# Backward pass between the two layers: four-slot z staging in the idle H and HD buffers, new semaphores for it, and an earlier state store

A Trainium2 kernel in raw Bass, reviewed for correctness before it was run.

## The reference

~~~python
import numpy as np
import jax
import jax.numpy as jnp
def _softmax(x, axis=-1):
    return jax.nn.softmax(x, axis=axis)
def _gelu(x):
    return jax.nn.gelu(x, approximate=True)
def _silu(x):
    return jax.nn.silu(x)
def _sigmoid(x):
    return jax.nn.sigmoid(x)
def _layernorm(x, axis=-1, eps=1e-05):
    m = jnp.mean(x, axis=axis, keepdims=True)
    v = jnp.var(x, axis=axis, keepdims=True)
    return (x - m) / jnp.sqrt(v + eps)
def _scatter_add(tgt, idx, src, axis=0):
    return tgt.at[idx].add(src)
def _segment_sum(src, seg, n):
    return jax.ops.segment_sum(src, seg, n)
kernel_name = 'mk_gnn_preln_d1_gnn_r64_4ef14d'
def setup_inputs(seed: int=0):
    np.random.seed(seed)
    _w = jnp.asarray
    def _rec_inputs():
        import jax
        import jax.numpy as jnp
        _gk = jax.random.key(seed)
        x = -0.000202 + 1 * jax.random.normal(jax.random.fold_in(_gk, 1), (100000, 64), jnp.float32)
        src = jax.random.randint(jax.random.fold_in(_gk, 2), (50000,), 0, 100000, jnp.int32)
        dst = jax.random.randint(jax.random.fold_in(_gk, 3), (50000,), 0, 100000, jnp.int32)
        _o = jnp.argsort(dst, stable=True)
        src = src[_o]
        dst = dst[_o]
        edge_attr_32 = 0.000189758 + 1.00013 * jax.random.normal(jax.random.fold_in(_gk, 11), (50000, 32), jnp.float32)
        return (x, src, dst, edge_attr_32)
    x, src, dst, edge_attr_32 = _rec_inputs()
    def _L0_gnn_setup():
        import jax, jax.numpy as jnp
        import numpy as np
        N_NODES = 100000
        N_EDGES = 25000
        D_IN = 64
        D_LAT = 64
        D_EDGE = 32
        N_ACT = 64
        NEG_SLOPE = 0.2
        def _leaky(x):
            return jnp.where(x > 0, x, NEG_SLOPE * x)
        def _gatv2(x, src, dst, eattr, W, b, We, att, bias, n_nodes):
            xl = x @ W + b
            m = _leaky(xl[src] + xl[dst] + eattr @ We)
            logits = m @ att
            mx = jax.ops.segment_max(logits, dst, num_segments=n_nodes)
            e = jnp.exp(logits - mx[dst])
            denom = jax.ops.segment_sum(e, dst, num_segments=n_nodes)
            alpha = e / denom[dst]
            out = jax.ops.segment_sum(xl[src] * alpha[:, None], dst, num_segments=n_nodes)
            return out + bias
        key = jax.random.key(seed)
        ks = jax.random.split(key, 13)
        s = 0.05
        x = jax.random.normal(ks[0], (N_NODES, D_IN), dtype=jnp.float32)
        edge_index = jax.random.randint(ks[1], (2, N_EDGES), 0, N_NODES, dtype=jnp.int32)
        edge_attr = jax.random.normal(ks[2], (N_EDGES, D_EDGE), dtype=jnp.float32)
        return {'x': x, 'edge_index': edge_index, 'edge_attr': edge_attr, 'W1': jax.random.normal(ks[3], (D_IN, D_LAT), dtype=jnp.float32) * s, 'b1': jax.random.normal(ks[4], (D_LAT,), dtype=jnp.float32) * s, 'We1': jax.random.normal(ks[5], (D_EDGE, D_LAT), dtype=jnp.float32) * s, 'att1': jax.random.normal(ks[6], (D_LAT,), dtype=jnp.float32) * s, 'bias1': jax.random.normal(ks[7], (D_LAT,), dtype=jnp.float32) * s, 'W2': jax.random.normal(ks[8], (D_LAT, N_ACT), dtype=jnp.float32) * s, 'b2': jax.random.normal(ks[9], (N_ACT,), dtype=jnp.float32) * s, 'We2': jax.random.normal(ks[10], (D_EDGE, N_ACT), dtype=jnp.float32) * s, 'att2': jax.random.normal(ks[11], (N_ACT,), dtype=jnp.float32) * s, 'bias2': jax.random.normal(ks[12], (N_ACT,), dtype=jnp.float32) * s}
    _L0_gnn_all = _L0_gnn_setup()
    _L0_gnn_in = {k: v for k, v in _L0_gnn_all.items() if k in ('W1', 'b1', 'We1', 'att1', 'bias1', 'W2', 'b2', 'We2', 'att2', 'bias2')}
    del _L0_gnn_all
    return {'x': x, 'src': src, 'dst': dst, 'edge_attr_32': edge_attr_32, 'L0_gnn_W1': _L0_gnn_in['W1'], 'L0_gnn_b1': _L0_gnn_in['b1'], 'L0_gnn_We1': _L0_gnn_in['We1'], 'L0_gnn_att1': _L0_gnn_in['att1'], 'L0_gnn_bias1': _L0_gnn_in['bias1'], 'L0_gnn_W2': _L0_gnn_in['W2'], 'L0_gnn_b2': _L0_gnn_in['b2'], 'L0_gnn_We2': _L0_gnn_in['We2'], 'L0_gnn_att2': _L0_gnn_in['att2'], 'L0_gnn_bias2': _L0_gnn_in['bias2']}
def reference(x, src, dst, edge_attr_32, L0_gnn_W1, L0_gnn_b1, L0_gnn_We1, L0_gnn_att1, L0_gnn_bias1, L0_gnn_W2, L0_gnn_b2, L0_gnn_We2, L0_gnn_att2, L0_gnn_bias2):
    import jax
    import jax.numpy as jnp
    def _L0_gnn_ref(x, edge_index, edge_attr, W1, b1, We1, att1, bias1, W2, b2, We2, att2, bias2):
        import jax, jax.numpy as jnp
        import numpy as np
        N_NODES = 100000
        N_EDGES = 25000
        D_IN = 64
        D_LAT = 64
        D_EDGE = 32
        N_ACT = 64
        NEG_SLOPE = 0.2
        def _leaky(x):
            return jnp.where(x > 0, x, NEG_SLOPE * x)
        def _gatv2(x, src, dst, eattr, W, b, We, att, bias, n_nodes):
            xl = x @ W + b
            m = _leaky(xl[src] + xl[dst] + eattr @ We)
            logits = m @ att
            mx = jax.ops.segment_max(logits, dst, num_segments=n_nodes)
            e = jnp.exp(logits - mx[dst])
            denom = jax.ops.segment_sum(e, dst, num_segments=n_nodes)
            alpha = e / denom[dst]
            out = jax.ops.segment_sum(xl[src] * alpha[:, None], dst, num_segments=n_nodes)
            return out + bias
        n = x.shape[0]
        src, dst = (edge_index[0], edge_index[1])
        deg = jax.ops.segment_sum(jnp.ones_like(dst, dtype=edge_attr.dtype), dst, num_segments=n)
        loop_attr = jax.ops.segment_sum(edge_attr, dst, num_segments=n) / jnp.maximum(deg, 1.0)[:, None]
        ar = jnp.arange(n, dtype=src.dtype)
        src_a = jnp.concatenate([src, ar])
        dst_a = jnp.concatenate([dst, ar])
        ea_a = jnp.concatenate([edge_attr, loop_attr], axis=0)
        h = _gatv2(x, src_a, dst_a, ea_a, W1, b1, We1, att1, bias1, n)
        action_logits = _gatv2(h, src_a, dst_a, ea_a, W2, b2, We2, att2, bias2, n)
        return action_logits
    edge_index = jnp.stack([src, dst])
    h = jnp.maximum(_layernorm(x, axis=-1), 0.0)
    x = x + _L0_gnn_ref(h, edge_index, edge_attr_32, L0_gnn_W1, L0_gnn_b1, L0_gnn_We1, L0_gnn_att1, L0_gnn_bias1, L0_gnn_W2, L0_gnn_b2, L0_gnn_We2, L0_gnn_att2, L0_gnn_bias2)
    return x
_drawn_inputs = setup_inputs
def setup_inputs(seed=0):
    import zlib
    import numpy as np
    out = dict(_drawn_inputs(seed))
    spreads = {}
    factors = {'edge_attr_32': 22.176,
     'L0_gnn_We1': 40.426,
     'L0_gnn_att1': 31.553,
     'L0_gnn_We2': 21.696,
     'L0_gnn_att2': 24.158}
    for name, (base, spread) in spreads.items():
        noise = np.random.default_rng([zlib.crc32(name.encode()), seed]).standard_normal(out[name].shape)
        drawn = base * np.exp(spread * noise) if base else spread * noise
        out[name] = jnp.asarray(drawn.astype(out[name].dtype))
    for name, factor in factors.items():
        out[name] = (out[name] * factor).astype(out[name].dtype)
    return out
~~~

## The kernel before

This version passed the check below.

Parts that the change does not touch are left out, as marked.

~~~python
from contextlib import ExitStack
from itertools import chain
import concourse.bass as bass
from concourse import mybir
F32 = mybir.dt.float32
I32 = mybir.dt.int32
BF16 = mybir.dt.bfloat16
ALU = mybir.AluOpType
ACT = mybir.ActivationFunctionType
AX_X = mybir.AxisListType.X
P = 128
T = 8
D = 64
DE = 32
W = D + DE
NEG_SLOPE = 0.2
EPS = 1e-5
FAR = -1e30
SKIP = 200000.0
RSQRT_MAGIC = float(0x5F3759DF)
LN_STEPS = 19
SM_STEPS = 7
AG_STEPS = 11
AT_STEPS = 4
def gnn_kernel(nc, x, src, dst, ea, W1, b1, We1, att1, bias1, W2, b2, We2, att2, bias2, out):
    N = x.shape[0]
    E = src.shape[0]
    C = -(-E // (P * T)) * T
    U = C // T
    EP = P * C
    ROWS = E - (P - 1) * C
    DB = P * T
    NDB = -(-N // DB)
    TAILP = (N - (NDB - 1) * DB) // T
    assert 0 < ROWS <= C and NDB == 2 * U and (N - (NDB - 1) * DB) % T == 0 and U % 2 == 1
    AHEAD = 4
    F = T * D
    ea_pad = nc.dram_tensor("ea_pad", (EP, DE), F32, kind="Internal").ap()
    z_tab = nc.dram_tensor("z_tab", (N, D), F32, kind="Internal").ap()
    st_all = nc.dram_tensor("st_all", (U * P, W * T), F32, kind="Internal").ap()
    xd_all = nc.dram_tensor("xd_all", (U * P, F), F32, kind="Internal").ap()
    el_all = nc.dram_tensor("el_all", (U * P, F), F32, kind="Internal").ap()
    z_all = nc.dram_tensor("z_all", (U * P * T, D), F32, kind="Internal").ap()
    zd_all = nc.dram_tensor("zd_all", (U * P, F), F32, kind="Internal").ap()
    dst_pad = nc.dram_tensor("dst_pad", (1, EP), I32, kind="Internal").ap()
    ends_sorted = nc.dram_tensor("ends_sorted", (EP, 2), I32, kind="Internal").ap()
    ea_sorted = nc.dram_tensor("ea_sorted", (EP, DE), F32, kind="Internal").ap()
    z_blk = z_all.rearrange("(u p t) d -> (u p) (t d)", p=P, t=T)
    ea_cols = ea_pad.rearrange("(p c) f -> p (c f)", p=P)
    with ExitStack() as ctx:
        def sb(name, shape, dt=F32):
            return ctx.enter_context(nc.sbuf_tensor(name, shape, dt))
        def ps(name, shape):
            return ctx.enter_context(nc.psum_tensor(name, shape, F32))
        def sem(name):
            return ctx.enter_context(nc.semaphore(name))
        src_i = sb("src_i", [P, C], I32)
        dst_i = sb("dst_i", [P, C], I32)
        gat_i = sb("gat_i", [P, U, 2, T], I32)
        sca_i = sb("sca_i", [P, C], I32)
        dext = sb("dext", [P, C + 2])
        edge_i = sb("edge_i", [P, 2], I32)
        same = sb("same", [P, C + 1])
        lastm = sb("lastm", [P, C])
        notlast = sb("notlast", [P, C])
        far = sb("far", [P, C])
# ... lines 67 to 84 left out
        G = T // 2
# ... lines 86 to 109 left out
        X = sb("X", [P, 2, 2 * T, D])
        XD = sb("XD", [P, 4, 2 * T, D])
        H = sb("H", [P, 2, 2 * T, D])
        HD = sb("HD", [P, 2, 2 * T, D])
        EA = sb("EA", [P, 2, T, DE])
        LA = sb("LA", [P, 2, T, DE])
        ST = sb("ST", [P, 2, W, T])
        H1 = sb("H1", [P, 2, T, D])
        ZE = sb("ZE", [P, 2, F])
        TD = sb("TD", [P, 2, 2, F])
        OD = sb("OD", [P, 2, 2 * T, D])
        EL = sb("EL", [P, 2, F])
        DX = sb("DX", [P, 2, 4 * T])
        EX = sb("EX", [P, 2, 4 * T])
# ... lines 124 to 132 left out
        V = sb("V", [P, W, T])
        RM = sb("RM", [P, W, T])
# ... lines 135 to 143 left out
        earlier, lower = (tile.rearrange("p a b d -> p (a b d)")[:, 0:G * C].rearrange("p (g c) -> p g c", g=G)
                          for tile in (H[:, :, :, :], HD[:, :, :, :]))
        HB = sb("HB", [P, W * T])
        HS = sb("HS", [P, W + 2])
        TS = sb("TS", [P, W + 2])
# ... lines 149 to 156 left out
        OT = sb("OT", [P, P + 1])
        QT = sb("QT", [P, P])
        CS = sb("CS", [P, P])
        loopm = sb("loopm", [P, DE])
        hht = sb("hht", [P, P])
        lpt = sb("lpt", [DE, P])
        srz = sb("srz", [D, 2, P])
        fixv = sb("fixv", [P, 2, D])
        fixt = sb("fixt", [D, P])
        zfix = sb("zfix", [P, D])
        tailc = sb("tailc", [P, D])
        ZD = sb("ZD", [P, 2, T, D])
        XR = sb("XR", [P, 2, T, D])
        ZL = sb("ZL", [P, 2, T, D])
        ZB = sb("ZB", [P, 2, T, D])
        ZS = [X[:, i // 2, i % 2 * T:(i % 2 + 1) * T, :] for i in range(4)]
        OE = [HD[:, i // 2, i % 2 * T:(i % 2 + 1) * T, :] for i in range(4)]
        gidx4 = [gidx[:, i // 2, i % 2 * T:(i % 2 + 1) * T] for i in range(4)]
        names = {}
        class Sems:
            def __getitem__(self, name):
                if name not in names:
                    names[name] = sem(name)
                return names[name]
        s = Sems()
        def turns(eng, first, peeled, end, body, by=2):
            for t in range(first, first + peeled):
                body(t, t % by)
            t0 = first + peeled
# ... lines 186 to 191 left out
        def known(k, n):
            return not isinstance(k, int) or k >= n
        def gathered(k, r):
            return (k - r) // 2 * (32 * T) + 32 * T if isinstance(k, int) else (k - r) * (16 * T) + 32 * T
        def scattered(k, r):
            return (k - r) // 2 * (16 * T) + 16 * T if isinstance(k, int) else (k - r) * (8 * T) + 16 * T
        def dma_uses(k, r, n=16, ring=2):
            return (k - r) // ring * n + n if isinstance(k, int) else (k - r) * (n // ring) + n
        def by_four(k, r):
            return dma_uses(k, r, 16 * T, 4)
        def wait(eng, signal, value, went_on):
            eng.wait_ge(signal, value)
            if not isinstance(value, int):
                eng.sem_inc(went_on, 1)
        block = ctx.enter_context(nc.Block())
        @block.sync
        def _(sp):
# ... lines 209 to 222 left out
            sp.dma_start(ea_pad[E:EP, :].rearrange("(a b) f -> a (b f)", a=16),
                         ZB[0:16, 0, :, :].rearrange("p t d -> p (t d)")[:, 0:padr // 16 * DE]).then_inc(s["ea_padded"], 16)
            for g in range(2):
                q = slice(g * D, (g + 1) * D)
# ... lines 227 to 278 left out
            def load_edge_features(k, r):
                if not known(k, 2):
                    wait(sp, s["ea_padded"], 32, s["sp_went_on"])
                else:
                    wait(sp, s["ea_turned"], k - 1, s["sp_went_on"])
                    wait(sp, s["attr_step"], (k - 1) * AT_STEPS, s["sp_went_on"])
                sp.dma_start(EA[:, r, :, :].rearrange("p t f -> p (t f)"),
                             ea_cols[:, bass.ds(k * (T * DE), T * DE)]).then_inc(s[f"ea_in{r}"], 16)
            def store_z_dense(k, r):
                wait(sp, s["z_dense_ready"], k + 1, s["sp_went_on"])
                n0 = k * (2 * DB)
                for b in range(2):
                    if isinstance(k, int) and k == U - 1 and b == 1:
                        sp.dma_start(z_tab[n0 + DB:N, :].rearrange("(p t) d -> p (t d)", p=TAILP),
                                     TD[0:TAILP, r, b, :]).then_inc(s[f"z_dense_saved{r}"], 16)
                    else:
                        sp.dma_start(z_tab[bass.ds(n0 + b * DB, DB), :].rearrange("(p t) d -> p (t d)", p=P),
                                     TD[:, r, b, :]).then_inc(s[f"z_dense_saved{r}"], 16)
            def store_out_dense(k, r):
                wait(sp, s["out_dense_done"], k + 1, s["sp_went_on"])
                n0 = k * (2 * DB)
                for b in range(2):
                    if isinstance(k, int) and k == U - 1 and b == 1:
                        sp.dma_start(out[n0 + DB:N, :].rearrange("(p t) d -> p t d", p=TAILP),
                                     OD[0:TAILP, r, T:2 * T, :]).then_inc(s[f"out_dense_saved{r}"], 16)
                    else:
                        sp.dma_start(out[bass.ds(n0 + b * DB, DB), :].rearrange("(p t) d -> p t d", p=P),
                                     OD[:, r, b * T:(b + 1) * T, :]).then_inc(s[f"out_dense_saved{r}"], 16)
            def turn(k, r4):
                r = r4 % 2
                late = isinstance(k, int) and k >= U
                if not late:
                    wait(sp, s[f"gathered{r}"], gathered(k, r), s["sp_went_on"])
                    sp.dma_start(xd_all[bass.ds(k * P, P), :],
                                 X[:, r, T:2 * T, :].rearrange("p t d -> p (t d)")).then_inc(s[f"xd_saved{r}"], 16)
                if known(k, 2) and not (late and k - 2 >= U):
                    wait(sp, s["h1_ready"], k - 1, s["sp_went_on"])
                    sp.dma_start(st_all[bass.ds((k - 2) * P, P), 0:F],
                                 ST[:, r, 0:D, :].rearrange("p f t -> p (f t)")).then_inc(s[f"state_saved{r}"], 16)
                    store_out_dense(k - 2, r)
                if not isinstance(k, int) or k + 1 < U:
                    load_edge_features(k + 1, 1 - r)
                if not isinstance(k, int) or k + 2 < U:
                    load_dense(k + 2, (r4 + 2) % 4)
                if not late:
                    wait(sp, s["attr_step"], k * AT_STEPS + 3, s["sp_went_on"])
                    sp.dma_start(st_all[bass.ds(k * P, P), F:W * T],
                                 ST[:, r, D:W, :].rearrange("p f t -> p (f t)")).then_inc(s[f"sums_saved{r}"], 16)
                if known(k, 3):
                    wait(sp, s["z_edge_ready"], k - 2, s["sp_went_on"])
                    sp.dma_start(z_blk[bass.ds((k - 3) * P, P), :], ZE[:, 1 - r, :]).then_inc(s[f"z_edge_saved{1 - r}"], 16)
                if not late:
                    wait(sp, s["el_ready"], k + 1, s["sp_went_on"])
                    sp.dma_start(el_all[bass.ds(k * P, P), :], EL[:, r, :]).then_inc(s[f"el_saved{r}"], 16)
                if known(k, 1) and not (late and k - 1 >= U):
                    store_z_dense(k - 1, 1 - r)
            load_dense(0, 0)
            load_edge_features(0, 0)
            load_dense(1, 1)
            turns(sp, 0, 4, U - 3, turn, 4)
            def load_ahead(n):
                wait(sp, s[f"z_edge_saved{n % 2}"], dma_uses(n, n % 2), s["sp_went_on"])
                if n >= 2:
                    wait(sp, s[f"z_scattered{n % 2}"], scattered(n - 2, n % 2), s["sp_went_on"])
                sp.dma_start(ZL[:, n % 2, :, :].rearrange("p t d -> p (t d)"),
                             z_blk[n * P:(n + 1) * P, :]).then_inc(s[f"z_back{n % 2}"], 16)
            for n in range(2):
                load_ahead(n)
            for k in range(U - 3, U + 3):
                turn(k, k % 4)
            for n in range(2, AHEAD):
                load_ahead(n)
            wait(sp, s["z_patched"], 16, s["sp_went_on"])
            def turn2(k, r):
                u = (U - 1) - k
                if not isinstance(k, int) or k - 2 < U - AHEAD:
                    wait(sp, s[f"z_scattered{r}"], scattered(k + (AHEAD - 2), r), s["sp_went_on"])
                if known(k, 2):
                    wait(sp, s["zd_ready"], k - 1, s["sp_went_on"])
                sp.dma_start(ZL[:, r, :, :].rearrange("p t d -> p (t d)"),
                             z_blk[bass.ds(u * P, P), :]).then_inc(s[f"z_back{r}"], 16)
                if known(k, 1):
                    store_zd(k - 1, 1 - r)
            def store_zd(k, r):
                u = (U - 1) - k
                wait(sp, s["zd_ready"], k + 1, s["sp_went_on"])
                sp.dma_start(zd_all[bass.ds(u * P, P), :],
                             ZB[:, r, :, :].rearrange("p t d -> p (t d)")).then_inc(s[f"zd_saved{r}"], 16)
            turns(sp, 0, 3, U - AHEAD + 2, turn2)
            for k in range(U - AHEAD + 2, U):
                turn2(k, k % 2)
            store_zd(U - 1, 0)
            for r in range(2):
                wait(sp, s[f"zd_saved{r}"], 16 * ((U + 1 - r) // 2), s["sp_went_on"])
                wait(sp, s[f"xd_saved{r}"], 16 * ((U + 1 - r) // 2), s["sp_went_on"])
                wait(sp, s[f"el_saved{r}"], 16 * ((U + 1 - r) // 2), s["sp_went_on"])
            def turn3(k, r):
                if known(k, 2):
                    wait(sp, s["agg2_done"], k - 1, s["sp_went_on"])
                    wait(sp, s["rows2_done"], k - 1, s["sp_went_on"])
                sp.dma_start(ZD[:, r, :, :].rearrange("p t d -> p (t d)"),
                             zd_all[bass.ds(k * P, P), :]).then_inc(s[f"dst2_in{r}"], 16)
                sp.dma_start(XR[:, r, :, :].rearrange("p t d -> p (t d)"),
# ... lines 382 to 385 left out
            def store_st(k, r):
                wait(sp, s["agg2_done"], k + 1, s["sp_went_on"])
                sp.dma_start(st_all[bass.ds(k * P, P), 0:F],
                             ST[:, r, 0:D, :].rearrange("p f t -> p (f t)")).then_inc(s[f"state2_saved{r}"], 16)
            turns(sp, 0, 3, U, turn3)
            store_st(U - 1, 0)
            for r in range(2):
# ... lines 393 to 396 left out
        def _(pool):
# ... lines 398 to 403 left out
            pool.iota(iota_p[:, :], pattern=[[0, 1]], base=0, channel_multiplier=1,
                      allow_small_or_imprecise_dtypes=True).then_inc(s["iotas"], 1)
            def gather(to, table, index, signal):
                pool.indirect_dma_start(out=to, out_offset=None, in_=table,
                                        in_offset=bass.IndirectOffsetOnAxis(ap=index, axis=0)).then_inc(signal, 16)
            def scatter(table, index, frm, signal, limit):
                pool.indirect_dma_start(out=table, out_offset=bass.IndirectOffsetOnAxis(ap=index, axis=0), in_=frm,
                                        in_offset=None, bounds_check=limit, oob_is_err=False).then_inc(signal, 16)
            wait(pool, s["flag_ready"], 1, s["pool_went_on"])
            with pool.If(pool.value_load(flag[0:1, 0:1]) > 0):
                wait(pool, s["ranked"], 1, s["pool_went_on"])
                pool.sem_inc(s["sort_slot_free"], 1)
                with pool.Fori(0, U) as u:
                    pool.tensor_copy(sidx[:, 0, :], sca_i[:, bass.ds(u * T, T)]).then_inc(s["sort_staged"], 1)
                    pool.tensor_copy(ends[:, :, 0], src_i[:, bass.ds(u * T, T)]).then_inc(s["sort_staged"], 1)
                    pool.tensor_copy(ends[:, :, 1], dst_i[:, bass.ds(u * T, T)]).then_inc(s["sort_staged"], 1)
                    wait(pool, s["sort_staged"], u * 3 + 3, s["pool_went_on"])
                    wait(pool, s["sort_ea_in"], u * 16 + 16, s["pool_went_on"])
                    for t in range(T):
                        scatter(ends_sorted, sidx[:, 0, t:t + 1], ends[:, t, :], s["sort_scattered"], EP - 1)
                        scatter(ea_sorted, sidx[:, 0, t:t + 1], EA[:, 0, t, :], s["sort_scattered"], EP - 1)
                    wait(pool, s["sort_scattered"], u * (32 * T) + 32 * T, s["pool_went_on"])
                    pool.sem_inc(s["sort_slot_free"], 1)
            def turn(k, r):
                if known(k, 2):
                    wait(pool, s["stats_read"], k - 1, s["pool_went_on"])
                    wait(pool, s["edges_step"], (k - 1) * 4, s["pool_went_on"])
                    wait(pool, s[f"xd_saved{r}"], dma_uses(k - 2, r), s["pool_went_on"])
                wait(pool, s["gidx_ready"], k + 1, s["pool_went_on"])
                for t in range(2 * T):
                    gather(X[:, r, t, :], x, gidx[:, r, t:t + 1], s[f"gathered{r}"])
            turns(pool, 0, 5, U, lambda k, r4: turn(k, r4 % 2), 4)
            def put_z(n, r, index):
                wait(pool, s[f"z_back{r}"], dma_uses(n, r), s["pool_went_on"])
                for t in range(T):
                    scatter(z_tab, index[:, t:t + 1], ZL[:, r, t, :], s[f"z_scattered{r}"], N - 1)
            wait(pool, s["head_idx"], 1, s["pool_went_on"])
            gather(xh[:, :], x, smi[:, 1:2], s["node_in"])
            for r in range(2):
                wait(pool, s[f"state_saved{r}"], 16 * ((U + 1 - r) // 2), s["pool_went_on"])
                wait(pool, s[f"sums_saved{r}"], 16 * ((U + 1 - r) // 2), s["pool_went_on"])
            gather(HB[:, :], st_all, smi[:, 0:1], s["head_in"])
            for r in range(2):
                wait(pool, s[f"z_dense_saved{r}"], 32 * ((U + 1 - r) // 2), s["pool_went_on"])
            for n in range(AHEAD):
                put_z(n, n % 2, sca_i[:, n * T:(n + 1) * T])
            for r in range(2):
                wait(pool, s[f"z_edge_saved{r}"], 16 * ((U + 1 - r) // 2), s["pool_went_on"])
            wait(pool, s["zfix_ready"], 1, s["pool_went_on"])
            scatter(z_all, smi[:, 3:4], zfix[:, :], s["z_patched"], U * P * T - 1)
            scatter(z_tab, smi[:, 2:3], zfix[:, :], s["z_fixed"], N - 1)
            wait(pool, s["z_fixed"], 16, s["pool_went_on"])
            for r in range(2):
                wait(pool, s[f"z_scattered{r}"], 16 * T * (AHEAD // 2), s["pool_went_on"])
            gather(tailc[:, :], z_tab, smi[:, 4:5], s["tail_in"])
            gather(zh[:, :], z_tab, smi[:, 1:2], s["zh_in"])
            def turn2(k, r4):
                wait(pool, s["sidx_ready"], k + 1, s["pool_went_on"])
                put_z(k + AHEAD, r4 % 2, sidx[:, r4 % 2, :])
            turns(pool, 0, 5, U - AHEAD, turn2, 4)
            for r in range(2):
                wait(pool, s[f"z_scattered{r}"], 16 * T * ((U + 1 - r) // 2), s["pool_went_on"])
                wait(pool, s[f"out_dense_saved{r}"], 32 * ((U + 1 - r) // 2), s["pool_went_on"])
            wait(pool, s["tail_in"], 16, s["pool_went_on"])
            def fetch(k, r):
                if known(k, 4):
                    wait(pool, s["agg2_done"], k - 3, s["pool_went_on"])
                    wait(pool, s["rows2_done"], k - 3, s["pool_went_on"])
                wait(pool, s["gidx_ready"], k + (U + 1), s["pool_went_on"])
                for t in range(T):
                    gather(ZS[r][:, t, :], z_tab, gidx4[r][:, t:t + 1], s[f"src2_in{r}"])
            def put(k, r):
                wait(pool, s["sidx_ready"], k + (U - AHEAD + 1), s["pool_went_on"])
                wait(pool, s["agg2_done"], k + 1, s["pool_went_on"])
                for t in range(T):
                    scatter(out, sidx[:, r, t:t + 1], OE[r][:, t, :], s[f"out_scattered{r}"], N - 1)
            def turn3(k, r):
                fetch(k, r)
                if known(k, 4):
                    put(k - 4, r)
            turns(pool, 0, 5, U, turn3, 4)
            for k in range(U - 4, U - 2):
                put(k, k % 4)
# ... lines 487 to 491 left out
            wait(pool, s["outfix_ready"], 1, s["pool_went_on"])
            scatter(out, smi[:, 2:3], zfix[:, :], s["out_fixed"], N - 1)
            for r in range(4):
                wait(pool, s[f"out_scattered{r}"], 16 * T * ((U + 3 - r) // 4), s["pool_went_on"])
# ... lines 496 to 501 left out
        links = {}
        def bc(ap, n):
            return ap.unsqueeze(2).to_broadcast([P, ap.shape[1], n])
        def weave(*chains):
# ... lines 506 to 510 left out
        def softmax_logits(dve, k, q, n):
            a = bass.ds(k * T, T)
            m = m_all[:, bass.ds(k * T + 1, T)]
            L = pL[:, q * 2 * T:q * 2 * T + T]
# ... lines 515 to 531 left out
        def aggregate(dve, k, q, n, hs, hd, relu, before_state):
# ... lines 533 to 539 left out
            if relu:
                dve.scalar_tensor_tensor(out=V[:, 0:D, :].rearrange("p f t -> p t f"), in0=hs, scalar=0.0,
                                         in1=bc(ex[1], D), op0=ALU.max, op1=ALU.mult).then_inc(step, 1)
            else:
                dve.tensor_tensor(V[:, 0:D, :].rearrange("p f t -> p t f"), hs, bc(ex[1], D), ALU.mult
# ... lines 545 to 574 left out
            else:
                dve.tensor_tensor(tmpf[:, 1, :, :], hd, bc(fin[:, 3, :], D), ALU.mult).then_inc(step, 1)
            yield
            dve.wait_ge(step, base + 11)
        @block.vector
        def _(dve):
# ... lines 581 to 613 left out
            with dve.If(dve.value_load(flag[0:1, 0:1]) > 0):
# ... lines 615 to 621 left out
                with dve.Fori(0, P) as i:
                    wait(dve, s["other_in"], i * 16 + 16, s["dve_went_on"])
                    dve.tensor_copy(other[:, :], other_i[:, :]).then_inc(s["other_ready"], 1)
                    wait(dve, s["other_ready"], i + 1, s["dve_went_on"])
                    with dve.Fori(0, C // G) as u:
                        a = bass.ds(u * G, G)
                        mine = dext[:, bass.ds(u * G + 1, G)]
                        done = (i * (C // G) + u) * 5
                        dve.tensor_tensor(earlier[:, :, :], iota_c[:, :].unsqueeze(1).to_broadcast([P, G, C]),
                                          bc(place[:, a], C), ALU.is_lt).then_inc(s["rank_step"], 1)
                        dve.tensor_tensor(lower[:, :, :], other[:, :].unsqueeze(1).to_broadcast([P, G, C]),
                                          bc(mine, C), ALU.subtract).then_inc(s["rank_step"], 1)
                        wait(dve, s["rank_step"], done + 2, s["dve_went_on"])
                        dve.tensor_tensor(lower[:, :, :], lower[:, :, :], earlier[:, :, :], ALU.is_lt
                                          ).then_inc(s["rank_step"], 1)
                        wait(dve, s["rank_step"], done + 3, s["dve_went_on"])
                        dve.tensor_reduce(lowers[:, :], lower[:, :, :], AX_X, ALU.add).then_inc(s["rank_step"], 1)
                        wait(dve, s["rank_step"], done + 4, s["dve_went_on"])
                        dve.tensor_tensor(rank[:, a], rank[:, a], lowers[:, :], ALU.add).then_inc(s["rank_step"], 1)
                        wait(dve, s["rank_step"], done + 5, s["dve_went_on"])
                    dve.tensor_scalar(place[:, :], place[:, :], -float(C), None, ALU.add).then_inc(s["placed"], 1)
                    wait(dve, s["placed"], i + 1, s["dve_went_on"])
                    dve.sem_inc(s["other_free"], 1)
                tell(dve.tensor_copy(sca_i[:, :], rank[:, :]))
# ... lines 646 to 732 left out
            def edge_attrs(k, r):
# ... lines 734 to 755 left out
                dve.tensor_tensor(LA[:, r, :, :], ST[:, r, D:W, :].rearrange("p f t -> p t f"),
                                  bc(rcnt[:, bass.ds(k * T, T)], DE), ALU.mult).then_inc(step, 1)
                yield
            def row_stats(k, r, r4):
# ... lines 760 to 815 left out
            def edge_rows(k, r):
                if known(k, 2):
                    dve.wait_ge(s["hd_turned"], k - 1)
                for side in range(2):
# ... lines 820 to 822 left out
                    base = k * 4 + side * 2
                    dve.tensor_tensor(h, X[:, r, c, :], bc(meanb[:, r, c], D), ALU.subtract).then_inc(step, 1)
                    yield
                    dve.wait_ge(step, base + 1)
                    dve.tensor_tensor(h, h, bc(rstd[:, r, c], D), ALU.mult).then_inc(step, 1)
                    yield
            def out_dense(k, r, r4):
# ... lines 830 to 841 left out
            def mean1(k, r):
# ... lines 843 to 848 left out
                dve.tensor_tensor(H1[:, r, :, :], tmpf[:, 0, :, :], tmpf[:, 1, :, :], ALU.add
                                  ).then_inc(s["h1_ready"], 1)
                yield
            def turn(k, r4):
# ... lines 853 to 916 left out
            def seam(layer, rT):
# ... lines 918 to 946 left out
                if layer == 0:
# ... lines 948 to 951 left out
                    link(dve, "seam", dve.tensor_scalar(loopm[:, :], HS[:, D:W], sm[:, 21:22], None, ALU.mult))
                node = hh if layer == 0 else zh
                if layer == 1:
                    dve.wait_ge(s["zh_in"], 16)
# ... lines 956 to 964 left out
                                                           in1=sm[:, 20:21], op0=ALU.mult, op1=ALU.add))
                link(dve, "seam", dve.reciprocal(sm[:, 22:23], sm[:, 21:22]))
                link(dve, "seam", dve.tensor_scalar(sm[:, 19:21], sm[:, 19:21], sm[:, 22:23], None, ALU.mult))
                link(dve, "seam", dve.tensor_scalar(fixv[:, 0, :], HS[:, 0:D], sm[:, 19:20], None, ALU.mult))
                link(dve, "seam", dve.scalar_tensor_tensor(out=fixv[:, 1, :], in0=node[:, :], scalar=sm[:, 20:21],
                                                           in1=fixv[:, 0, :], op0=ALU.mult, op1=ALU.add))
            seam(0, 0)
            dve.sem_inc(s["fixv_ready"], 1)
            dve.wait_ge(s["zfix_made"], 1)
            link(dve, "seam", dve.tensor_tensor(zfix[:, :], pM[:, 0:D], cb[:, :], ALU.add), s["zfix_ready"], 1)
            link(dve, "seam", dve.memset(m_all[:, 0:1], FAR))
            dve.wait_ge(s["tail_in"], 16)
            def turn2(k, r):
                u = (U - 1) - k
                a = bass.ds(u * T, T)
                base = k * (T + 1)
                wait(dve, s[f"z_back{r}"], dma_uses(k + AHEAD, r), s["dve_went_on"])
                if known(k, 2):
                    wait(dve, s[f"zd_saved{r}"], dma_uses(k - 2, r), s["dve_went_on"])
                dve.tensor_tensor(ZB[:, r, :, :], ZL[:, r, :, :], bc(lastm[:, a], D), ALU.mult
                                  ).then_inc(s["back_step"], 1)
                for n, t in enumerate(reversed(range(T))):
                    prev = ZB[:, r, t + 1, :] if t + 1 < T else (ZB[:, 1 - r, 0, :] if known(k, 1) else tailc[:, :])
                    wait(dve, s["back_step"], base + n + 1, s["dve_went_on"])
                    ins = dve.scalar_tensor_tensor(out=ZB[:, r, t, :], in0=prev,
                                                   scalar=notlast[:, bass.ds(u * T + t, 1)], in1=ZB[:, r, t, :],
                                                   op0=ALU.mult, op1=ALU.add).then_inc(s["back_step"], 1)
                wait(dve, s["back_step"], base + T + 1, s["dve_went_on"])
                dve.sem_inc(s["zd_ready"], 1)
            turns(dve, 0, 3, U, turn2)
            def turn3(k, r4):
                r = r4 % 2
                n = k + U
                dve.wait_ge(s[f"dst2_in{r}"], dma_uses(k, r, 48))
                weave(softmax_logits(dve, k, r, n))
                def before_state():
                    if known(k, 2):
                        dve.wait_ge(s[f"state2_saved{r}"], dma_uses(k - 2, r))
                weave(aggregate(dve, k, r, n, ZS[r4], ZD[:, r, :, :], False, before_state))
                dve.tensor_tensor(tmpf[:, 0, :, :], tmpf[:, 0, :, :], tmpf[:, 1, :, :], ALU.add
                                  ).then_inc(s["mean2_ready"], 1)
                dve.wait_ge(s["mean2_ready"], k + 1)
                if known(k, 4):
                    dve.wait_ge(s[f"out_scattered{r4}"], by_four(k - 4, r4))
                dve.tensor_tensor(OE[r4], tmpf[:, 0, :, :], XR[:, r, :, :], ALU.add
                                  ).then_inc(s["agg2_done"], 1)
            turns(dve, 0, 5, U, turn3, 4)
            seam(1, 0)
            dve.tensor_tensor(zfix[:, :], fixv[:, 1, :], xh[:, :], ALU.add).then_inc(s["outfix_ready"], 1)
        @block.scalar
        def _(act):
            def exps(k, q, n):
# ... lines 1017 to 1019 left out
                if known(n, 1):
                    act.wait_ge(s["agg_step"], (n - 1) * AG_STEPS + 5)
                act.activation(RM[:, 0:D, 1:T], EX[:, q, 1:T].unsqueeze(1).to_broadcast([P, D, T - 1]),
                               ACT.Copy).then_inc(s["decay_ready"], 1)
# ... lines 1024 to 1037 left out
            def dense_rows(k, r, r4, b):
# ... lines 1039 to 1042 left out
                for t in range(b * T, (b + 1) * T):
                    c = slice(2 * T + t, 2 * T + t + 1)
                    last = act.activation(HD[:, r, t, :], XD[:, r4, t, :], ACT.Relu,
                                          bias=nmr[:, r, c], scale=rstd[:, r, c])
                last.then_inc(s["dense0_normed" if b == 0 else "dense_normed"], 1)
            def first_part(k, r, r4):
                dense_rows(k, r, r4, 0)
# ... lines 1050 to 1082 left out
            def z_edges_out(k, r):
                act.wait_ge(s["z_edge_made"], k + 1)
                if known(k, 2):
                    act.wait_ge(s[f"z_edge_saved{r}"], dma_uses(k - 2, r))
                act.activation(ZE[:, r, :], pZ[:, :], ACT.Copy).then_inc(s["z_edge_ready"], 1)
            def rows_to_gather(k, r, layer=0):
# ... lines 1089 to 1094 left out
            def rows_to_scatter(u, r):
                act.activation(sidx[:, r, :], sca_i[:, bass.ds(u * T, T)], ACT.Copy).then_inc(s["sidx_ready"], 1)
            act.wait_ge(s["gat_i_ready"], 2)
            for k in range(2):
# ... lines 1099 to 1101 left out
            def turn(k, r4):
# ... lines 1103 to 1112 left out
                if known(k, 3):
                    z_edges_out(k - 3, 1 - r)
                if not late:
                    second_part(k, r, r4)
                if before:
                    z_dense_out(k - 1, 1 - r)
                if not late:
                    third_part(k, r)
                if known(k, 2) and not (late and k - 2 >= U):
                    edges_out(k - 2, r)
            turns(act, 0, 4, U - 2, turn, 4)
            for k in range(U - 2, U + 3):
                turn(k, k % 4)
# ... lines 1126 to 1132 left out
                    act.activation(lpt[:, :], pT[0][0:DE, P:2 * P], ACT.Copy)
                act.activation(hht[0:D, :], pT[0][0:D, 0:P], ACT.Copy).then_inc(s["node_out"], 1)
                act.wait_ge(s["loop_rows"], layer + 1)
                act.activation(srz[:, 0, :], pM[0:D, 0:P], ACT.Relu, bias=zb[0:D, layer:layer + 1])
                act.activation(srz[:, 1, :], pM[0:D, 0:P], ACT.Identity, bias=zb[0:D, layer:layer + 1]
                               ).then_inc(s["loop_leaky"], 1)
                act.wait_ge(s["seam_exps_asked"], 2 * layer + 2)
                act.activation(sm[:, 19:21], sm[:, 17:19], ACT.Exp).then_inc(s["seam_exps"], 1)
            seam(0)
            act.wait_ge(s["fix_turned"], 1)
            act.activation(fixt[:, :], pT[0][0:D, 0:P], ACT.Copy).then_inc(s["fixt_ready"], 1)
            def turn2(k, r):
                if known(k, 2):
                    act.wait_ge(s[f"z_scattered{r}"], scattered(k + (AHEAD - 2), r))
                rows_to_scatter((U - 1) - k, r)
            turns(act, 0, 3, U - AHEAD, turn2)
            for k in range(4):
                rows_to_gather(k, k, 1)
            for r in range(2):
                act.wait_ge(s[f"z_scattered{r}"], 16 * T * ((U + 1 - r) // 2))
            def scatter_rows(k, r):
                if known(k, 4):
                    act.wait_ge(s[f"out_scattered{r}"], by_four(k - 4, r))
                rows_to_scatter(k, r)
            def turn3(k, r):
                n = k + U
                leaky_rows(n, 1, "mz_m", "mz_s")
                exps(k, r % 2, n)
                if not isinstance(k, int) or k + 4 < U:
                    act.wait_ge(s[f"src2_in{r}"], by_four(k, r))
                    rows_to_gather(k + 4, r, 1)
                if known(k, 1):
                    scatter_rows(k - 1, (r - 1) % 4)
            turns(act, 0, 5, U - 4, turn3, 4)
            for k in range(U - 4, U):
                turn3(k, k % 4)
# ... lines 1169 to 1171 left out
        def _(pe):
# ... lines 1173 to 1178 left out
            def logits(n, q, layer):
                for i, ready in enumerate(("mz_m", "mz_s")):
                    pe.wait_ge(s[ready], n + 1)
                    if i == 0 and known(n, 1):
                        pe.wait_ge(s["soft_step"], (n - 1) * SM_STEPS + SM_STEPS)
                    for j in range(T // 2):
# ... lines 1185 to 1247 left out
            def turn_edges(k, r, dense_ahead):
                pe.wait_ge(s["h1_ready"], k + 1)
                if dense_ahead:
                    pe.wait_ge(s["dense0_out"], k + 3)
# ... lines 1252 to 1326 left out
            def turn3(k, r4):
                r = r4 % 2
                n = k + U
                pe.wait_ge(s[f"src2_in{r4}"], by_four(k, r4))
                pe.wait_ge(s[f"dst2_in{r}"], dma_uses(k, r, 48))
                pe.wait_ge(s["mz_m"], n)
# ... lines 1333 to 1352 left out
_INS = ["x", "src", "dst", "edge_attr_32"] + [f"L0_gnn_{n}" for n in
        ("W1", "b1", "We1", "att1", "bias1", "W2", "b2", "We2", "att2", "bias2")]
def kernel(**inputs):
# ... lines 1356 to 1360 left out
    for name in _INS:
        a = np.ascontiguousarray(inputs[name])
        arrays[f"in_{name}"] = a
        args.append(nc.dram_tensor(f"in_{name}", a.shape, mybir.dt.from_np(a.dtype), kind="ExternalInput").ap())
    out = nc.dram_tensor("out_0", tuple(inputs["x"].shape), F32, kind="ExternalOutput").ap()
# ... lines 1366 to 1369 left out
~~~

## The change

The change removes the separate two-slot `ZL` buffer. Blocks of z are staged in four slots laid over `H`, which layer one no longer needs, so loads, scatters and the backward scan can run further ahead of each other. The last four blocks, which are only read back and never scattered again, go into four slots `ZT` over `HD`, so those loads need not wait for a free slot. The store of the layer-one state also starts as soon as the scan has written it, on `agg_step`, and no longer waits for `h1_ready`.

~~~diff
--- before.py
+++ after.py
@@ -33,8 +33,9 @@
     NDB = -(-N // DB)
     TAILP = (N - (NDB - 1) * DB) // T
     assert 0 < ROWS <= C and NDB == 2 * U and (N - (NDB - 1) * DB) % T == 0 and U % 2 == 1
     AHEAD = 4
+    assert AHEAD == 4
     F = T * D
     ea_pad = nc.dram_tensor("ea_pad", (EP, DE), F32, kind="Internal").ap()
     z_tab = nc.dram_tensor("z_tab", (N, D), F32, kind="Internal").ap()
     st_all = nc.dram_tensor("st_all", (U * P, W * T), F32, kind="Internal").ap()
@@ -166,11 +167,12 @@
         zfix = sb("zfix", [P, D])
         tailc = sb("tailc", [P, D])
         ZD = sb("ZD", [P, 2, T, D])
         XR = sb("XR", [P, 2, T, D])
-        ZL = sb("ZL", [P, 2, T, D])
         ZB = sb("ZB", [P, 2, T, D])
         ZS = [X[:, i // 2, i % 2 * T:(i % 2 + 1) * T, :] for i in range(4)]
+        ZL = [H[:, i // 2, i % 2 * T:(i % 2 + 1) * T, :] for i in range(4)]
+        ZT = [HD[:, i // 2, i % 2 * T:(i % 2 + 1) * T, :] for i in range(4)]
         OE = [HD[:, i // 2, i % 2 * T:(i % 2 + 1) * T, :] for i in range(4)]
         gidx4 = [gidx[:, i // 2, i % 2 * T:(i % 2 + 1) * T] for i in range(4)]
         names = {}
         class Sems:
@@ -311,9 +313,9 @@
                     wait(sp, s[f"gathered{r}"], gathered(k, r), s["sp_went_on"])
                     sp.dma_start(xd_all[bass.ds(k * P, P), :],
                                  X[:, r, T:2 * T, :].rearrange("p t d -> p (t d)")).then_inc(s[f"xd_saved{r}"], 16)
                 if known(k, 2) and not (late and k - 2 >= U):
-                    wait(sp, s["h1_ready"], k - 1, s["sp_went_on"])
+                    wait(sp, s["agg_step"], (k - 2) * AG_STEPS + 6, s["sp_went_on"])
                     sp.dma_start(st_all[bass.ds((k - 2) * P, P), 0:F],
                                  ST[:, r, 0:D, :].rearrange("p f t -> p (f t)")).then_inc(s[f"state_saved{r}"], 16)
                     store_out_dense(k - 2, r)
                 if not isinstance(k, int) or k + 1 < U:
@@ -335,39 +337,35 @@
             load_dense(0, 0)
             load_edge_features(0, 0)
             load_dense(1, 1)
             turns(sp, 0, 4, U - 3, turn, 4)
-            def load_ahead(n):
-                wait(sp, s[f"z_edge_saved{n % 2}"], dma_uses(n, n % 2), s["sp_went_on"])
-                if n >= 2:
-                    wait(sp, s[f"z_scattered{n % 2}"], scattered(n - 2, n % 2), s["sp_went_on"])
-                sp.dma_start(ZL[:, n % 2, :, :].rearrange("p t d -> p (t d)"),
-                             z_blk[n * P:(n + 1) * P, :]).then_inc(s[f"z_back{n % 2}"], 16)
-            for n in range(2):
-                load_ahead(n)
             for k in range(U - 3, U + 3):
                 turn(k, k % 4)
-            for n in range(2, AHEAD):
-                load_ahead(n)
+            for n in range(AHEAD):
+                wait(sp, s[f"z_edge_saved{n % 2}"], dma_uses(n, n % 2), s["sp_went_on"])
+                sp.dma_start(ZL[n], z_blk[n * P:(n + 1) * P, :].rearrange("p (t d) -> p t d", t=T)
+                             ).then_inc(s[f"z_back{n}"], 16)
             wait(sp, s["z_patched"], 16, s["sp_went_on"])
-            def turn2(k, r):
+            def turn2(k, r4):
                 u = (U - 1) - k
-                if not isinstance(k, int) or k - 2 < U - AHEAD:
-                    wait(sp, s[f"z_scattered{r}"], scattered(k + (AHEAD - 2), r), s["sp_went_on"])
-                if known(k, 2):
-                    wait(sp, s["zd_ready"], k - 1, s["sp_went_on"])
-                sp.dma_start(ZL[:, r, :, :].rearrange("p t d -> p (t d)"),
-                             z_blk[bass.ds(u * P, P), :]).then_inc(s[f"z_back{r}"], 16)
+                back = z_blk[bass.ds(u * P, P), :].rearrange("p (t d) -> p t d", t=T)
+                if isinstance(k, int) and k >= U - AHEAD:
+                    sp.dma_start(ZT[k - (U - AHEAD)], back).then_inc(s["z_tail_back"], 16)
+                else:
+                    wait(sp, s[f"z_scattered{r4}"], by_four(k, r4), s["sp_went_on"])
+                    if known(k, 4):
+                        wait(sp, s["zd_ready"], k - 3, s["sp_went_on"])
+                    sp.dma_start(ZL[r4], back).then_inc(s[f"z_back{r4}"], 16)
                 if known(k, 1):
-                    store_zd(k - 1, 1 - r)
+                    store_zd(k - 1, (r4 - 1) % 2)
             def store_zd(k, r):
                 u = (U - 1) - k
                 wait(sp, s["zd_ready"], k + 1, s["sp_went_on"])
                 sp.dma_start(zd_all[bass.ds(u * P, P), :],
                              ZB[:, r, :, :].rearrange("p t d -> p (t d)")).then_inc(s[f"zd_saved{r}"], 16)
-            turns(sp, 0, 3, U - AHEAD + 2, turn2)
-            for k in range(U - AHEAD + 2, U):
-                turn2(k, k % 2)
+            turns(sp, 0, 5, U - AHEAD, turn2, 4)
+            for k in range(U - AHEAD, U):
+                turn2(k, k % 4)
             store_zd(U - 1, 0)
             for r in range(2):
                 wait(sp, s[f"zd_saved{r}"], 16 * ((U + 1 - r) // 2), s["sp_went_on"])
                 wait(sp, s[f"xd_saved{r}"], 16 * ((U + 1 - r) // 2), s["sp_went_on"])
@@ -433,11 +431,11 @@
                 for t in range(2 * T):
                     gather(X[:, r, t, :], x, gidx[:, r, t:t + 1], s[f"gathered{r}"])
             turns(pool, 0, 5, U, lambda k, r4: turn(k, r4 % 2), 4)
             def put_z(n, r, index):
-                wait(pool, s[f"z_back{r}"], dma_uses(n, r), s["pool_went_on"])
+                wait(pool, s[f"z_back{r}"], dma_uses(n, r, 16, 4), s["pool_went_on"])
                 for t in range(T):
-                    scatter(z_tab, index[:, t:t + 1], ZL[:, r, t, :], s[f"z_scattered{r}"], N - 1)
+                    scatter(z_tab, index[:, t:t + 1], ZL[r][:, t, :], s[f"z_scattered{r}"], N - 1)
             wait(pool, s["head_idx"], 1, s["pool_went_on"])
             gather(xh[:, :], x, smi[:, 1:2], s["node_in"])
             for r in range(2):
                 wait(pool, s[f"state_saved{r}"], 16 * ((U + 1 - r) // 2), s["pool_went_on"])
@@ -445,25 +443,26 @@
             gather(HB[:, :], st_all, smi[:, 0:1], s["head_in"])
             for r in range(2):
                 wait(pool, s[f"z_dense_saved{r}"], 32 * ((U + 1 - r) // 2), s["pool_went_on"])
             for n in range(AHEAD):
-                put_z(n, n % 2, sca_i[:, n * T:(n + 1) * T])
+                put_z(n, n, sca_i[:, n * T:(n + 1) * T])
             for r in range(2):
                 wait(pool, s[f"z_edge_saved{r}"], 16 * ((U + 1 - r) // 2), s["pool_went_on"])
             wait(pool, s["zfix_ready"], 1, s["pool_went_on"])
             scatter(z_all, smi[:, 3:4], zfix[:, :], s["z_patched"], U * P * T - 1)
             scatter(z_tab, smi[:, 2:3], zfix[:, :], s["z_fixed"], N - 1)
             wait(pool, s["z_fixed"], 16, s["pool_went_on"])
-            for r in range(2):
-                wait(pool, s[f"z_scattered{r}"], 16 * T * (AHEAD // 2), s["pool_went_on"])
+            for r in range(4):
+                wait(pool, s[f"z_scattered{r}"], 16 * T, s["pool_went_on"])
             gather(tailc[:, :], z_tab, smi[:, 4:5], s["tail_in"])
             gather(zh[:, :], z_tab, smi[:, 1:2], s["zh_in"])
             def turn2(k, r4):
                 wait(pool, s["sidx_ready"], k + 1, s["pool_went_on"])
-                put_z(k + AHEAD, r4 % 2, sidx[:, r4 % 2, :])
+                put_z(k + AHEAD, r4, sidx[:, r4, :])
             turns(pool, 0, 5, U - AHEAD, turn2, 4)
+            for r in range(4):
+                wait(pool, s[f"z_scattered{r}"], 16 * T * ((U + 3 - r) // 4), s["pool_went_on"])
             for r in range(2):
-                wait(pool, s[f"z_scattered{r}"], 16 * T * ((U + 1 - r) // 2), s["pool_went_on"])
                 wait(pool, s[f"out_dense_saved{r}"], 32 * ((U + 1 - r) // 2), s["pool_went_on"])
             wait(pool, s["tail_in"], 16, s["pool_went_on"])
             def fetch(k, r):
                 if known(k, 4):
@@ -973,16 +972,22 @@
             dve.wait_ge(s["zfix_made"], 1)
             link(dve, "seam", dve.tensor_tensor(zfix[:, :], pM[:, 0:D], cb[:, :], ALU.add), s["zfix_ready"], 1)
             link(dve, "seam", dve.memset(m_all[:, 0:1], FAR))
             dve.wait_ge(s["tail_in"], 16)
-            def turn2(k, r):
+            def turn2(k, r4):
+                r = r4 % 2
                 u = (U - 1) - k
                 a = bass.ds(u * T, T)
                 base = k * (T + 1)
-                wait(dve, s[f"z_back{r}"], dma_uses(k + AHEAD, r), s["dve_went_on"])
+                if isinstance(k, int) and k >= U - AHEAD:
+                    back = ZT[k - (U - AHEAD)]
+                    wait(dve, s["z_tail_back"], 16 * (k - (U - AHEAD) + 1), s["dve_went_on"])
+                else:
+                    back = ZL[r4]
+                    wait(dve, s[f"z_back{r4}"], dma_uses(k + AHEAD, r4, 16, 4), s["dve_went_on"])
                 if known(k, 2):
                     wait(dve, s[f"zd_saved{r}"], dma_uses(k - 2, r), s["dve_went_on"])
-                dve.tensor_tensor(ZB[:, r, :, :], ZL[:, r, :, :], bc(lastm[:, a], D), ALU.mult
+                dve.tensor_tensor(ZB[:, r, :, :], back, bc(lastm[:, a], D), ALU.mult
                                   ).then_inc(s["back_step"], 1)
                 for n, t in enumerate(reversed(range(T))):
                     prev = ZB[:, r, t + 1, :] if t + 1 < T else (ZB[:, 1 - r, 0, :] if known(k, 1) else tailc[:, :])
                     wait(dve, s["back_step"], base + n + 1, s["dve_went_on"])
@@ -990,9 +995,11 @@
                                                    scalar=notlast[:, bass.ds(u * T + t, 1)], in1=ZB[:, r, t, :],
                                                    op0=ALU.mult, op1=ALU.add).then_inc(s["back_step"], 1)
                 wait(dve, s["back_step"], base + T + 1, s["dve_went_on"])
                 dve.sem_inc(s["zd_ready"], 1)
-            turns(dve, 0, 3, U, turn2)
+            turns(dve, 0, 5, U - AHEAD, turn2, 4)
+            for k in range(U - AHEAD, U):
+                turn2(k, k % 4)
             def turn3(k, r4):
                 r = r4 % 2
                 n = k + U
                 dve.wait_ge(s[f"dst2_in{r}"], dma_uses(k, r, 48))
@@ -1141,16 +1148,16 @@
             seam(0)
             act.wait_ge(s["fix_turned"], 1)
             act.activation(fixt[:, :], pT[0][0:D, 0:P], ACT.Copy).then_inc(s["fixt_ready"], 1)
             def turn2(k, r):
-                if known(k, 2):
-                    act.wait_ge(s[f"z_scattered{r}"], scattered(k + (AHEAD - 2), r))
+                if known(k, 4):
+                    act.wait_ge(s[f"z_scattered{r}"], by_four(k, r))
                 rows_to_scatter((U - 1) - k, r)
-            turns(act, 0, 3, U - AHEAD, turn2)
+            turns(act, 0, 5, U - AHEAD, turn2, 4)
             for k in range(4):
                 rows_to_gather(k, k, 1)
-            for r in range(2):
-                act.wait_ge(s[f"z_scattered{r}"], 16 * T * ((U + 1 - r) // 2))
+            for r in range(4):
+                act.wait_ge(s[f"z_scattered{r}"], 16 * T * ((U + 3 - r) // 4))
             def scatter_rows(k, r):
                 if known(k, 4):
                     act.wait_ge(s[f"out_scattered{r}"], by_four(k - 4, r))
                 rows_to_scatter(k, r)
~~~

## The check

The check is the build for the chip, then a run in the instruction-level simulator with its race detector on. The run must end, and the outputs must be finite and agree with the reference within bounds. The ways it can end:

A. it passes
B. a data race: two accesses to the same memory (SBUF, PSUM or DRAM) that nothing orders, a PSUM bank conflict among them
C. a semaphore race: a wait that different increments can meet, or an increment or clear that is not ordered with a wait and can change what the wait sees
D. deadlock or hang: instructions wait on each other for ever, whether the build finds the cycle, the simulator stops, or the run times out
E. NaN or inf turns up in an output or on the way
F. wrong values: finite, but they differ from the reference by more than the check allows
G. a read of memory that was never written or still holds another tile's data, or an access out of bounds
H. the build refuses the kernel: no space, an operand or instruction that the hardware rules do not allow, or a check of the builder such as low-precision accumulation
I. the chip stops the program with an error

## The review, before the run

Sizes: C = 392, U = 49, AHEAD = 4, U - AHEAD = 45. The `turns(..., 0, 5, U - AHEAD, turn2, 4)` loops on all four engines peel 5 turns, then run 40 = 10 × 4.

**`H` as `ZL`, first use.** The ahead loads follow SP's turn 51, which waits `z_edge_ready` ≥ 49. That follows PE's wait on `h1_ready` ≥ 49, so the layer-one aggregates and transposes that read `H` are finished. The hidden part of the DVE seam is assumed not to use `H`. Safe as far as shown.

**`ZL` ring.** SP turn2(k) overwrites slot k % 4 after two waits. `by_four(k, r4)` on `z_scattered` covers put_z(k), and `zd_ready` ≥ k - 3 covers DVE turn2(k-4). `z_back{r4}` is awaited at `dma_uses(k + AHEAD, r4, 16, 4)`, which is 32 at k = 0; the first 16 was the ahead load. Each slot's next load is ordered behind its last use. Safe.

**`sidx` and totals.** Layer two already uses four `sidx` slots. ACT's wait for put_z(k) matches the slot's former reader. The final counts (U + 3 - r) // 4 are 13, 12, 12, 12, which sum to 49. Safe.

**State store.** `agg_step` ≥ (k-2)·11 + 6 comes from one in-order engine. ACT already overwrites `RM[:, 0:D, 1:T]` after step 5, so the scan that reads `RM` and writes `ST` is very probably done by then. SP's other transfers in that turn have their own waits. Likely safe.

**`HD` as `ZT`, then `OE`.** The loads follow `z_patched`, after layer one. DVE reads `ZT` before its own later `OE` writes, with waits between. The data slots are disjoint.

**`z_tail_back`: least trust.** All four tail loads increment this one semaphore, while DVE waits at the values 16, 32, 48 and 64.
- SP issues ZT[0] in turn 45, then `store_zd(44)` waits `zd_ready` ≥ 45, then turn 46 issues ZT[1].
- `zd_ready` = 45 means only that DVE finished turn2(44), which read `ZL[0]` and never waited on `z_tail_back`. Nothing makes ZT[0] complete before ZT[1] is issued.
- DVE's wait for 16 in turn2(45) can therefore be met by increments of ZT[0], of ZT[1], or of a mix.
- The same holds for 32 with ZT[1] and ZT[2], and for 48 with ZT[2] and ZT[3]. Only 64 is unambiguous.

The Trainium skill's "DMA: Bandwidth & Descriptors" page says completion on one issuing engine is not FIFO, and that two transfers in flight sharing a semaphore can satisfy a wait early. It asks for one semaphore per in-flight slot. Every other ring visible here keeps that rule (`z_back{r}`, `src2_in{r}`, `zd_saved{r}`). In simulated time ZT[0] probably lands first, since a whole DVE turn lies between the two issues, so the values would be right. The ordering argument is still missing.

**`z_fixed` against put_z(0): second doubt.** Formerly SP's load 2 waited for `z_scattered0`, so put_z(0) had landed before the `zfix` scatter into `z_tab`. Now all four puts may still be in flight, because the `z_scattered` waits come after it. If head rows also appear in `sca_i`, two writes to one row are unordered. The old code already let puts 2 and 3 overlap that scatter, and `out_fixed` also precedes its waits, so the rows may be disjoint by construction. The mask computation is not shown.

**Deadlock.** The ahead loads need only `z_edge_saved`, `z_patched` needs those loads, the seam and stores that SP issues before those loads, and the rings have no cycle.

**Shapes, numerics, space.** The slots are contiguous [128, 8, 64] views, the arithmetic is unchanged, SBUF use falls, and five semaphores are added.

Chances: A 24%, B 17%, C 48%, D 2%, E 1%, F 4%, G 2%, H 1%, I 1%.

Forecast: C

## The result

The version failed with a semaphore race.

~~~text
SemaphoreRace: SP (I-878) increments semaphore 155:z_tail_back from 16 to 32 and is not ordered after DVE (I-5061)'s wait for it >= 16, which can be met by SP (I-875) (incremented it to 16) and also by this update: on hardware the wait may pass after either.
~~~

## The repair

A later version passed the same check. Against the failing version:

~~~diff
--- before.py
+++ after.py
@@ -343,19 +343,19 @@
             for n in range(AHEAD):
                 wait(sp, s[f"z_edge_saved{n % 2}"], dma_uses(n, n % 2), s["sp_went_on"])
                 sp.dma_start(ZL[n], z_blk[n * P:(n + 1) * P, :].rearrange("p (t d) -> p t d", t=T)
                              ).then_inc(s[f"z_back{n}"], 16)
             wait(sp, s["z_patched"], 16, s["sp_went_on"])
             def turn2(k, r4):
                 u = (U - 1) - k
                 back = z_blk[bass.ds(u * P, P), :].rearrange("p (t d) -> p t d", t=T)
                 if isinstance(k, int) and k >= U - AHEAD:
-                    sp.dma_start(ZT[k - (U - AHEAD)], back).then_inc(s["z_tail_back"], 16)
+                    sp.dma_start(ZT[k - (U - AHEAD)], back).then_inc(s[f"z_tail_back{k - (U - AHEAD)}"], 16)
                 else:
                     wait(sp, s[f"z_scattered{r4}"], by_four(k, r4), s["sp_went_on"])
                     if known(k, 4):
                         wait(sp, s["zd_ready"], k - 3, s["sp_went_on"])
                     sp.dma_start(ZL[r4], back).then_inc(s[f"z_back{r4}"], 16)
                 if known(k, 1):
                     store_zd(k - 1, (r4 - 1) % 2)
             def store_zd(k, r):
                 u = (U - 1) - k
@@ -974,19 +974,19 @@
             link(dve, "seam", dve.memset(m_all[:, 0:1], FAR))
             dve.wait_ge(s["tail_in"], 16)
             def turn2(k, r4):
                 r = r4 % 2
                 u = (U - 1) - k
                 a = bass.ds(u * T, T)
                 base = k * (T + 1)
                 if isinstance(k, int) and k >= U - AHEAD:
                     back = ZT[k - (U - AHEAD)]
-                    wait(dve, s["z_tail_back"], 16 * (k - (U - AHEAD) + 1), s["dve_went_on"])
+                    wait(dve, s[f"z_tail_back{k - (U - AHEAD)}"], 16, s["dve_went_on"])
                 else:
                     back = ZL[r4]
                     wait(dve, s[f"z_back{r4}"], dma_uses(k + AHEAD, r4, 16, 4), s["dve_went_on"])
                 if known(k, 2):
                     wait(dve, s[f"zd_saved{r}"], dma_uses(k - 2, r), s["dve_went_on"])
                 dve.tensor_tensor(ZB[:, r, :, :], back, bc(lastm[:, a], D), ALU.mult
                                   ).then_inc(s["back_step"], 1)
                 for n, t in enumerate(reversed(range(T))):
                     prev = ZB[:, r, t + 1, :] if t + 1 < T else (ZB[:, 1 - r, 0, :] if known(k, 1) else tailc[:, :])
~~~

## Which parts matter

Each of these was run through the same check:

- only the part of the repair at lines 352 to 352 (from `sp.dma_start(ZT[k - (U - AHEAD)], back).then_inc(s["z_tail_back"], 16)`) of the failing version: deadlocked ("DeadlockException: Deadlock detected! / simulate(): machine quiescent with 5 timeline(s) still parked — deadlock: /   core 0 I-2111: parked on SemWait { wait: SyncWait { sync_type: semaphore, id: 161, ant_name: Some("agg2_done"), wait_mode: sem_ge_imm, wait_value: Some(1), wait_reg: None }, receive_overhead_ns: 8 }")
- only the part of the repair at lines 983 to 983 (from `wait(dve, s["z_tail_back"], 16 * (k - (U - AHEAD) + 1), s["dve_went_on`) of the failing version: deadlocked ("DeadlockException: Deadlock detected! / simulate(): machine quiescent with 5 timeline(s) still parked — deadlock: /   core 0 I-2111: parked on SemWait { wait: SyncWait { sync_type: semaphore, id: 158, ant_name: Some("agg2_done"), wait_mode: sem_ge_imm, wait_value: Some(1), wait_reg: None }, receive_overhead_ns: 8 }")

## Why

All four tail loads raise one semaphore, and DVE waits on it at values in between. With U = 49 and AHEAD = 4 the tail turns are k = 45, 46, 47 and 48. SP runs `sp.dma_start(ZT[k - (U - AHEAD)], back).then_inc(s["z_tail_back"], 16)` in each of them. DVE waits for `16 * (k - (U - AHEAD) + 1)`, which is 16, 32, 48 and 64.

The value 16 occurs only in DVE's turn2(45), so I-5061 is that wait. No other printed line touches `z_tail_back`. The step from 0 to 16 is therefore the load of ZT[0] (I-875), and the step from 16 to 32 is the load of ZT[1] (I-878). The numbers fit the code: after the load in SP's turn2(45) come the wait and the store of `store_zd(44, ...)`, and then the load in turn2(46).

The only wait between the two loads is `wait(sp, s["zd_ready"], k + 1, s["sp_went_on"])` with k = 44, that is `zd_ready` ≥ 45. DVE makes that increment at the end of its turn2(44), which reads `ZL[0]` and comes before I-5061 in DVE's order. SP may therefore issue the load of ZT[1] before DVE has passed its wait for 16. Nothing makes the load of ZT[0] complete before that issue either. The increment of the second load can thus help to meet the wait meant for the first, which is what the message says.

The same arithmetic applies to the next two waits. The load of ZT[2] follows `zd_ready` ≥ 46, after the wait for 16 but not after the wait for 32. The load of ZT[3] stands in the same relation to the wait for 48. Only the wait for 64 needs all four loads. The tool printed the first pair only.

The earlier version kept this order. Its loads alternated between two `z_back` semaphores, and every load with k ≥ 2 first waited `zd_ready` ≥ k - 1. DVE had then passed its wait for the previous load on the same semaphore. The tail branch of the change has no such wait, and it puts all loads on one semaphore.

The repair gives each slot its own semaphore, `z_tail_back0` to `z_tail_back3`, with one increment of 16 and one wait for 16. Each wait can now be met only by the load whose data DVE reads next. This cures the missing order and does not merely quiet the check.

The two edited lines are halves of one rename, and the runs of parts show that both are needed. With the SP line alone, DVE still waits on `z_tail_back`, which nothing raises. With the DVE line alone, DVE waits on `z_tail_back0`, which nothing raises. In both cases DVE stops in turn2(45). Its turn3(0), which first increments `agg2_done`, comes later in DVE's code. The printed waiter for `agg2_done` ≥ 1 is thus downstream of the stopped engine. In the printed lines, Pool reaches such a wait in `fetch(4)`, while SP is held earlier at `store_zd(45, ...)`.

The rest of the change stays in the version that passed and has no part in the fault: `ZL` over `H`, `ZT` over `HD`, the four-slot `z_back` and `z_scattered`, and the state store on `agg_step`. Two semaphores chosen by the parity of k would also be ordered by the existing `zd_ready` waits (not run). No run shows whether any value was ever read early.

## On a chip

It could do harm on a chip. The Trainium skill's page "DMA: Bandwidth & Descriptors" says that transfers from one issuing engine need not complete in order, and reports stale partitions when two transfers in flight shared a semaphore; here DVE could multiply old `HD` contents from ZT[0] into `ZB`. How often is not shown, and by the code the first load has about one DVE turn of lead over the second.

## The review in hindsight

The review was right in both cause and letter. The step that decided it was to ask what `zd_ready` = 45 proves: "DVE finished turn2(44), which read `ZL[0]` and never waited on `z_tail_back`." That showed the wait between the two SP loads to be one turn too early, where it could have passed for an ordering.

The list of waits for 16, 32 and 48, with 64 as the only safe one, agrees with the code, and the tool confirmed the first entry. The second doubt, the `zfix` scatter into `z_tab` beside put_z(0), was left open with a fair reason. The repaired version keeps those lines and passed, so the checker does not object to them.

## What to carry to other kernels

When several DMAs in flight raise one semaphore and a consumer waits at values in between, check for each wait that the next increment is issued only after the consumer has passed it, or only after all the DMAs that the wait counts are known to be complete. Find which turn of the consumer the producer's wait really proves; a wait that proves one turn too few leaves that increment unordered. Where loads are let run further ahead, consider a semaphore for each slot, or a single wait for the full total, and then make the same check again for each slot's next use. Rename the increment and the wait together, because either half alone deadlocked here.
